# A change to a kernel

A Trainium2 kernel in raw Bass. Each change is traced through the code before it is run; then its result is given, and at the end why.

## The inputs

From the reference program:

~~~python
kernel_name = 'mk_seq_preln_d1_jaxref_r4_c6da50'
_drawn_inputs = setup_inputs
def setup_inputs(seed: int=0):
    np.random.seed(seed)
    _w = jnp.asarray
    def _L0_attn_setup():
        import jax, jax.numpy as jnp
        import numpy as np
        B, T, D = (4, 1024, 256)
        HD = 64
        H = D // HD
        C = 64
        key = jax.random.key(seed)
        k1, k2, k3 = jax.random.split(key, 3)
        out = jax.random.normal(k1, (B, T, D), jnp.float32)
        W_write = jax.random.normal(k2, (D, D), jnp.float32) * 0.03
        W_read = jax.random.normal(k3, (D, D), jnp.float32) * 0.03
        decay = jnp.full((H,), 4.6, jnp.float32)
        log_alpha = jnp.log(jnp.full((H,), 0.03, jnp.float32))
        return {'out': out, 'W_write': W_write, 'W_read': W_read, 'decay': decay, 'log_alpha': log_alpha}
    _L0_attn_in = _L0_attn_setup()
    def _L0_ffn_setup():
        import jax, jax.numpy as jnp
        import numpy as np
        NUM_EXPERTS = 8
        TOP_K = 2
        key = jax.random.key(seed)
        ks = jax.random.split(key, 6)
        B, S, D, F = (2, 512, 256, 1024)
        E = NUM_EXPERTS
        sd = 1.0 / np.sqrt(D)
        sf = 1.0 / np.sqrt(F)
        return {'x': jax.random.normal(ks[0], (B, S, D), dtype=jnp.float32), 'gate_w': jax.random.normal(ks[1], (E, D), dtype=jnp.float32) * sd, 'w1': jax.random.uniform(ks[2], (F, E, D), dtype=jnp.float32, minval=-sd, maxval=sd), 'b1': jax.random.uniform(ks[3], (E, F), dtype=jnp.float32, minval=-sd, maxval=sd), 'w2': jax.random.uniform(ks[4], (D, E, F), dtype=jnp.float32, minval=-sf, maxval=sf), 'b2': jax.random.uniform(ks[5], (E, D), dtype=jnp.float32, minval=-sf, maxval=sf)}
    _L0_ffn_in = _L0_ffn_setup()
    _d = {'L0_attn_out': _L0_attn_in['out'], 'L0_attn_W_write': _L0_attn_in['W_write'], 'L0_attn_W_read': _L0_attn_in['W_read'], 'L0_attn_decay': _L0_attn_in['decay'], 'L0_attn_log_alpha': _L0_attn_in['log_alpha'], 'L0_ffn_gate_w': _L0_ffn_in['gate_w'], 'L0_ffn_w1': _L0_ffn_in['w1'], 'L0_ffn_b1': _L0_ffn_in['b1'], 'L0_ffn_w2': _L0_ffn_in['w2'], 'L0_ffn_b2': _L0_ffn_in['b2']}
    _x0 = _d['L0_attn_out']
    _d['L0_attn_out'] = jax.random.normal(jax.random.fold_in(jax.random.key(seed), 1), (2, 2048, 256), dtype=_x0.dtype)
    del _x0
    return _d
def setup_inputs(seed=0):
    import zlib
    import numpy as np
    out = dict(_drawn_inputs(seed))
    spreads = {'L0_attn_decay': (4.599999904632568, 0.2), 'L0_attn_log_alpha': (-3.5065579414367676, 0.2)}
    factors = {'L0_ffn_b1': 8.0, 'L0_ffn_b2': 8.0}
    for name, (base, spread) in spreads.items():
        noise = np.random.default_rng([zlib.crc32(name.encode()), seed]).standard_normal(out[name].shape)
        drawn = base * np.exp(spread * noise) if base else spread * noise
        out[name] = jnp.asarray(drawn.astype(out[name].dtype))
    for name, factor in factors.items():
        out[name] = (out[name] * factor).astype(out[name].dtype)
    return out
~~~

## The kernel

This version passes the check below. Parts that the changes do not touch are left out, as marked.

~~~python
from contextlib import ExitStack
import numpy as np
import concourse.bass as bass
from concourse import mybir
F32 = mybir.dt.float32
F16 = mybir.dt.float16
BF16 = mybir.dt.bfloat16
I32 = mybir.dt.int32
U32 = mybir.dt.uint32
ALU = mybir.AluOpType
ACT = mybir.ActivationFunctionType
AX = mybir.AxisListType
P = 128
B, T, D = 2, 2048, 256
H, HD = 4, 64
E, F = 8, 1024
KD = D // P
MF = F // P
NCH = T // P
TOK = B * T
EPS = 1e-5
TILE = 256
SQ = 32
NQ = P // SQ
CAP = TILE + TOK
HALF = TILE // 2
NW = -(-(2 * TOK - E * (TILE - 1)) // TILE)
NN = (2 * TOK - NW * TILE + E * (HALF - 1)) // HALF
NT = NW + NN
ROW = D + E + 1
# ... lines 31 to 36 left out
LAG = 5
ROWS = 4
# ... lines 39 to 59 stand in the diff
def constants():
    c = np.zeros((P, NCONST), np.float32)
    p = np.arange(P)[:, None]
    f = np.arange(P)[None, :]
    def put(name, value):
        a, w = CONST[name]
        c[:, a:a + w] = value
# ... lines 67 to 75 left out
    put("padtoken", TOK + 2 * p + np.arange(2)[None, :])
    put("padrow", (E - 1) * CAP + 2 * p + np.arange(2)[None, :])
    put("place", P * np.arange(2)[None, :] + p)
# ... lines 79 to 85 stand in the diff
        def sb(name, shape, dt=F32):
            return ctx.enter_context(nc.sbuf_tensor(name, shape, dt))
        def sem(name):
            return ctx.enter_context(nc.semaphore(name))
# ... lines 90 to 94 left out
        def const_of(name, rows=P):
            a, w = CONST[name]
            return consts[0:rows, a:a + w]
        ident = const_of("ident")
        before = const_of("before")
        before16 = sb("before16", [P, P], BF16)
        ones16 = sb("ones16", [P, P], BF16)
# ... lines 102 to 114 left out
        warm = sb("warm", [P, 1])
        zcol = sb("zcol", [P, B * KD, 1])
        base = sb("base", [P, E])
# ... lines 118 to 124 stand in the diff
        zrow = compare[:, 0:2 * D]
        tab_i = sb("tab_i", [P, 2 * NT], I32)
        tile_row_i = tab_i[:, 0:NT]
        tile_exp_i = tab_i[:, NT:2 * NT]
# ... lines 129 to 135 left out
        at = [0]
# ... lines 137 to 154 left out
        row = row_words.rearrange("p (s b w) -> p s b w", s=ROWS, b=2)
        ww_words = row_words[:, 0:KD * D]
        end_one = at[0]
        at[0] = 0
# ... lines 159 to 162 left out
        h_hi = carve(4 * TILE).bitcast(F16).rearrange("p (s w) -> p s w", s=4)
# ... lines 164 to 174 left out
        by_batch = lambda v: v.rearrange("p (b e) -> p b e", b=B)
# ... lines 176 to 182 left out
        logit = by_batch(small(B * E))
        top = by_batch(small(B * 8))
        top_at = by_batch(small(B * 8, U32))
        shifted = by_batch(small(B * E))
        masked = by_batch(small(B * E))
        esum, rsum = small(B), small(B)
        slot_i = small(ROWS * B * 2, I32).rearrange("p (s w) -> p s w", s=ROWS)
        slots = by_batch(small(B * E))
        assert small_at[0] <= 188
# ... lines 192 to 197 stand in the diff
        ps_mT = psum[:, 1, :].rearrange("p (b k t) -> p b k t", b=2, k=KD)
        ps_rank = psum[:, 7, 0:B * E].rearrange("p (b e) -> p b e", b=B)
        ps_total = psum[:, 7, B * E:B * E + E]
# ... lines 201 to 208 left out
        const_in = sem("const_in")
        decay_in = sem("decay_in")
        proj_in = sem("proj_in")
        read_in = sem("read_in")
        gate_in = sem("gate_in")
        setup_act = sem("setup_act")
        setup_dve = sem("setup_dve")
# ... lines 216 to 218 left out
        row_out = [sem(f"row_out{s}") for s in range(ROWS)]
        x1_out = [sem(f"x1_out{s}") for s in range(2)]
        zrow_out = sem("zrow_out")
        S = {n: sem(n) for n in (
# ... lines 223 to 229 left out
        early_done = sem("early_done")
        wide_done = sem("wide_done")
        half_done = sem("half_done")
        table_step = sem("table_step")
        pad_out = sem("pad_out")
        padrow_done = sem("padrow_done")
        pad_sent = sem("pad_sent")
        b2_in = [sem(f"b2_in{s}") for s in range(2)]
        tile_ld = [sem(f"tile_ld{s}") for s in range(4)]
        rows_ld = [sem(f"rows_ld{s}") for s in range(2)]
        S2 = {n: sem(n) for n in ("gate_done", "turned_done", "thi_done", "tlo_done", "prep_done", "h_ps", "act_done", "hhi_done", "split_done", "l2_done", "ylow_done", "ybias_done",
                                  "yout_done")}
        added = sem("added")
        block = ctx.enter_context(nc.Block())
        def active(n, lag):
            return 0 <= n - lag < NCH
        def reached(eng, name, n):
            if n >= 0:
                eng.wait_ge(S[name], n + 1)
# ... lines 249 to 251 left out
        def scattered(eng, m):
            if m >= 0:
                eng.wait_ge(row_out[m % ROWS], 64 * (m // ROWS + 1))
# ... lines 255 to 271 left out
        def came(eng, name, i):
            if i >= 0:
                eng.wait_ge(S2[name], i + 1)
# ... lines 275 to 286 left out
        def _(sp):
# ... lines 288 to 302 left out
            def step(n):
# ... lines 304 to 368 left out
        def _(pool):
# ... lines 370 to 377 left out
            def step(n):
                par = n % 2
                for lag, moments, ve, rs, shift, got, mid, end, last, used, ago in (
# ... lines 381 to 384 left out
                    if active(n, lag):
# ... lines 386 to 393 left out
                        pool.tensor_tensor(shift, shift, rs, ALU.mult).then_inc(S[last], 1)
                if active(n, 5):
# ... lines 396 to 398 left out
                    for b in range(B):
                        for k in range(2):
                            at_bk = slot_i[:, m % ROWS, 2 * b + k:2 * b + k + 1]
                            pool.indirect_dma_start(
                                out=sent, out_offset=bass.IndirectOffsetOnAxis(ap=at_bk, axis=0),
                                in_=row[:, m % ROWS, b, :], in_offset=None).then_inc(row_out[m % ROWS], 16)
                if n == 2:
# ... lines 406 to 408 left out
                    for c in range(2):
                        pool.indirect_dma_start(
# ... lines 411 to 418 stand in the diff
                    pool.wait_ge(x1_out[1], 16 * 5)
                if i == NE:
                    stored(pool)
                in_tile(pool, i)
                if i > 0:
                    pool.wait_ge(added, 16 * UNIT[i])
                for u in units(i):
                    came(pool, "ybias_done", u)
                    at_u = tile_in[:, u % 8, E:E + 1].bitcast(I32)
# ... lines 428 to 434 stand in the diff
        def _(a):
            for src, dst in ((decay, gam), (log_alpha, alphas)):
                a.dma_start(dst[:, 0:H], src.rearrange("(a h) -> a h", a=1).to_broadcast([P, H])).then_inc(decay_in, 16)
            a.wait_ge(decay_in, 32)
            a.activation(gam[:], gam[:], ACT.Exp, scale=-1.0).then_inc(setup_act, 1)
# ... lines 440 to 443 left out
            a.activation(decayK[:], lng[:, 0:H], ACT.Exp, scale=const_of("left")).then_inc(setup_act, 1)
# ... lines 445 to 448 left out
            a.activation(decayC[:], lng[:, H:H + KD], ACT.Exp, scale=float(P)).then_inc(setup_act, 1)
# ... lines 450 to 454 left out
            def split_high(j):
                a.wait_ge(w_in[j % 4], 16 * (j // 4 + 1))
                reached(a, "wlo_done", j - AHEAD)
                a.activation(halves[:, j * 2 * PIECE:j * 2 * PIECE + PIECE], weights[:, (j + AHEAD) * PIECE:(j + AHEAD + 1) * PIECE],
                             ACT.Copy, scale=WSCALE).then_inc(S["whi_done"], 1)
            def normed_transposed(m):
                reached(a, "mT_ps", m)
                reached(a, "logit_ps", m - 1)
                a.activation(xmT.rearrange("p b k t -> p (b k t)"), ps_mT.rearrange("p b k t -> p (b k t)"),
                             ACT.Copy).then_inc(S["mT_done"], 1)
            def high_tile(i):
# ... lines 466 to 468 left out
                a.activation(turned[:, i % 2, 0, :, 0:n].rearrange("p k (g t) -> p k g t", t=SQ),
                             tileT[:, 0:KD * n].rearrange("p (g k t) -> p k g t", k=KD, t=SQ),
                             ACT.Copy).then_inc(S2["thi_done"], 1)
# ... lines 472 to 477 stand in the diff
                    a.wait_ge(setup_dve, 14)
                scattered(a, m - ROWS)
# ... lines 480 to 542 left out
            def step(n):
                if 1 < n <= NCH + 1:
                    last_column(n - 1)
                if active(n, 1):
                    chunk_high(n - 1)
                for j in splits(n)[0:1]:
                    split_high(j)
                if active(n, 1):
                    chunk_residual(n - 1)
                if active(n, 5):
                    exponential(n - 5)
                if 1 <= n < NCH:
                    chunk_keys(n - 1)
                for j in splits(n)[1:2] if len(splits(n)) > 2 else ():
                    split_high(j)
                if active(n, 2):
                    chunk_values(n - 2)
                if active(n, 4):
                    normed_transposed(n - 4)
                for j in splits(n)[2:] if len(splits(n)) > 2 else splits(n)[1:]:
                    split_high(j)
                if active(n, 0):
                    chunk_normalise(n)
                if n == NCH + 1:
# ... lines 567 to 572 stand in the diff
            chunk_high(1)
            a.wait_ge(setup_act, 6)
# ... lines 575 to 583 left out
            def gelu(g):
                i = GROUP_TILE[g]
                came(a, "h_ps", g)
                if g == GROUP[i]:
                    came(a, "prep_done", i)
                if g == 0:
                    reached(a, "read_ps", NCH - 1)
                    reached(a, "state_ps", NCH - 2)
                came(a, "split_done", g - 2)
                n = rows_of(i)
                per = 2 * TILE // n
                for m in range(per):
                    mm = per * (g - GROUP[i]) + m
                    last = a.activation(act[:, g % 2, m * n:(m + 1) * n], ps_h[:, g % 2, m * n:(m + 1) * n],
                                        ACT.Gelu_apprx_tanh, scale=1.0 / WSCALE, bias=b1_cur[:, i % 2, mm:mm + 1])
                last.then_inc(S2["act_done"], 1)
            def gated_bias(i):
                came(a, "prep_done", i)
                a.wait_ge(b2_in[i % 2], 16 * (i // 2 + 1))
                added_unit(a, UNIT[i + 1] - 5)
# ... lines 604 to 624 stand in the diff
                if g - 3 == GROUP[i + 1] - 2:
                    gated_bias(i)
        @block.vector
        def _(v):
            v.memset(ones16[:], 1.0).then_inc(setup_dve, 1)
            def split_low(j):
                reached(v, "whi_done", j)
                v.scalar_tensor_tensor(out=halves[:, j * 2 * PIECE + PIECE:(j + 1) * 2 * PIECE],
                                       in0=weights[:, (j + AHEAD) * PIECE:(j + AHEAD + 1) * PIECE], scalar=WSCALE,
                                       in1=halves[:, j * 2 * PIECE:j * 2 * PIECE + PIECE], op0=ALU.mult,
                                       op1=ALU.subtract).then_inc(S["wlo_done"], 1)
# ... lines 636 to 641 left out
            def largest(m):
                reached(v, "logit_done", m)
                for b in range(B):
# ... lines 645 to 651 stand in the diff
                last.then_inc(S["top_at_done"], 1)
            def choose(m):
                reached(v, "top_at_done", m)
                v.tensor_tensor(pick[:], const_of("experts").unsqueeze(1).unsqueeze(1).to_broadcast([P, B, 2, E]),
                                top_at[:, :, 0:2].unsqueeze(3).to_broadcast([P, B, 2, E]),
# ... lines 657 to 668 stand in the diff
                v.tensor_tensor(slots, ps_rank, base[:].unsqueeze(1).to_broadcast([P, B, E]),
                                ALU.add).then_inc(S["slots_done"], 1)
                reached(v, "esum_done", m)
                v.reciprocal(rsum, esum).then_inc(S["rsum_done"], 1)
                reached(v, "slots_done", m)
                v.tensor_tensor(base[:], ps_total, base[:], ALU.add).then_inc(S["base_done"], 1)
                v.tensor_tensor(picked[:], pick[:], slots.unsqueeze(2).to_broadcast([P, B, 2, E]),
                                ALU.mult).then_inc(S["picked_done"], 1)
                reached(v, "rsum_done", m)
                reached(v, "masked_done", m)
                scattered(v, m - ROWS)
                v.tensor_tensor(row[:, m % ROWS, :, D:D + E], masked, rsum.unsqueeze(2).to_broadcast([P, B, E]),
                                ALU.mult).then_inc(S["gates_done"], 1)
                v.tensor_copy(row[:, m % ROWS, :, ROW - 1].bitcast(I32),
                              token_i[:, 2 * m:2 * m + 2]).then_inc(S["token_done"], 1)
                reached(v, "picked_done", m)
                with nc.allow_low_precision(reason="whole numbers below 2**24"):
                    v.tensor_reduce(slot_i[:, m % ROWS], picked[:].rearrange("p b k e -> p (b k) e"), AX.X,
                                    ALU.add).then_inc(S["slot_i_done"], 1)
# ... lines 688 to 703 left out
            def logits(m):
                reached(v, "logit_ps", m)
                reached(v, "top_at_done", m - 1)
                v.tensor_copy(logit, ps_logit).then_inc(S["logit_done"], 1)
# ... lines 708 to 752 left out
            def step(n):
# ... lines 754 to 798 left out
            def link(ins):
                count[0] += 1
                ins.then_inc(table_step, 1)
# ... lines 802 to 813 stand in the diff
                link(v.tensor_reduce(ends, c4, AX.X, ALU.add))
            def early_count():
                reached(v, "base_done", NCH - LAG - 1)
# ... lines 817 to 823 stand in the diff
                c5 = cmp[:, 0:NE * E].rearrange("p (t e) -> p t e", t=NE)
                spread = ends.unsqueeze(1).to_broadcast([P, NE, E])
                link(v.tensor_tensor(c5, tileno.unsqueeze(2).to_broadcast([P, NE, E]), spread, ALU.is_ge))
                v.tensor_reduce(t_exp[:, t], c5, AX.X, ALU.add)
                v.tensor_tensor(spare, ends, tiles, ALU.subtract)
                c6 = cmp2[:, 0:NE * E].rearrange("p (t e) -> p t e", t=NE)
# ... lines 830 to 836 left out
                link(v.scalar_tensor_tensor(out=t_start[:, t], in0=t_off[:, t], scalar=float(TILE), in1=t_base[:, t],
                                            op0=ALU.mult, op1=ALU.add))
                v.scalar_tensor_tensor(out=firsts, in0=firsts, scalar=float(TILE), in1=const_of("region"),
                                       op0=ALU.mult, op1=ALU.add)
# ... lines 841 to 907 stand in the diff
                came(v, "act_done", GROUP[max(i - 1, 0)] - 1)
                v.tensor_copy(b1_cur[:, i % 2], b1T[:].rearrange("p e m -> p (e m)")[:, bass.ds(e * MF, MF)])
                in_tile(v, i)
                came(v, "yout_done", UNIT[i + 1] - 9)
                for u in units(i):
                    own = tile_in[:, u % 8, bass.ds(e, 1)]
# ... lines 914 to 920 stand in the diff
                came(v, "gate_done", i)
# ... lines 922 to 924 left out
                last.then_inc(S2["prep_done"], 1)
            def turn(i):
                v.wait_ge(rows_ld[i % 2], 16 * NQ * (i // 2 + 1))
                came(v, "tlo_done", i - 1)
                w = slice(0, KD * rows_of(i))
                v.transpose(tileT[:, w], tile_rows[:, i % 2, w]).then_inc(S2["turned_done"], 1)
            def low_tile(i):
                came(v, "thi_done", i)
                n = rows_of(i)
                view = lambda part: turned[:, i % 2, part, :, 0:n].rearrange("p k (g t) -> p k g t", t=SQ)
# ... lines 935 to 943 stand in the diff
            def finish(i):
                came(v, "yout_done", UNIT[i + 1] - 1)
                came(v, "l2_done", GROUP[i + 1] - 1)
                for u in units(i):
                    v.scalar_tensor_tensor(out=yout[:, u % 4], in0=ps_y[u % 4][:, 1],
                                           scalar=gate_scaled[:, u % 8:u % 8 + 1], in1=yout[:, u % 4], op0=ALU.mult,
                                           op1=ALU.add).then_inc(S2["ylow_done"], 1)
                for u in units(i):
                    came(v, "ylow_done", u)
                    v.scalar_tensor_tensor(out=yout[:, u % 4], in0=ps_y[u % 4][:, 0],
                                           scalar=gate_scaled[:, u % 8:u % 8 + 1], in1=yout[:, u % 4], op0=ALU.mult,
                                           op1=ALU.add).then_inc(S2["ybias_done"], 1)
            def forget():
                v.wait_ge(setup_act, 1)
                v.tensor_scalar(gam[:], gam[:], 1.0, None, ALU.add).then_inc(setup_dve, 1)
                v.wait_ge(setup_dve, 2)
                v.reciprocal(gam[:], gam[:]).then_inc(setup_dve, 1)
            def spread_heads():
                for got, table in ((1, alphas), (2, lng)):
                    v.wait_ge(setup_act, got)
                    for side in range(2):
                        rows = slice(side * HD, (side + 1) * HD)
# ... lines 966 to 1027 left out
            chunk_queries(1)
            for j in splits(2):
# ... lines 1030 to 1084 stand in the diff
            def keep_warm(times):
                for _ in range(times):
# ... lines 1087 to 1115 left out
            def rank(m):
                reached(pe, "mask_done", m)
                if m == 0:
                    pe.wait_ge(setup_dve, 18)
# ... lines 1120 to 1129 stand in the diff
                if m != 1:
                    reached(pe, "queries_done", m - 1)
# ... lines 1132 to 1159 left out
            def reads(m):
# ... lines 1161 to 1168 left out
                for b in range(B):
                    for k in range(KD):
                        for side in range(2):
                            h = 2 * k + side
                            pe.matmul(ps_read[side * HD:(side + 1) * HD, b, k], vals[:, b, h * HD:(h + 1) * HD],
                                      scores[:, b, side, k], start=(b == 0 and k == 0), stop=True,
                                      skip_group_check=True)
# ... lines 1176 to 1193 left out
            def step(n):
                if active(n, 1):
                    turn_chunk(n - 1)
                if active(n, 3):
                    project(n - 3)
                if active(n, 4):
                    turn_normed(n - 4)
                if active(n, 2):
                    values(n - 2)
                if active(n, 2):
                    weigh(n - 2)
                if active(n, 5):
                    rank(n - 5)
                if 2 <= n <= NCH:
                    states(n - 2)
                if active(n, 4):
                    score_experts(n - 4)
                if active(n, 2):
                    reads(n - 2)
# ... lines 1213 to 1225 left out
            def w2_of(e, m):
                both_halves = halves[:, bass.ds(e * EW + (2 * (2 + m // 4) * PIECE + m % 4 * D), 2 * PIECE)]
# ... lines 1228 to 1234 stand in the diff
                for n, e in enumerate(got):
                    e_of[i + n] = e
            def pair(f, z):
# ... lines 1238 to 1252 left out
                for r in range(4):
                    if f is not None:
# ... lines 1255 to 1260 left out
                        if r == 3:
                            last.then_inc(S2["h_ps"], 1)
                    if z is not None:
# ... lines 1264 to 1270 left out
                        at = slice(mm * cols + c * P, mm * cols + (c + 1) * P)
                        pe.matmul(to, h_hi[:, z % 4, at], w2_of(e_of[t], m), start=(m == 0), stop=(m == MF - 1),
                                  skip_group_check=True)
                        last = pe.matmul(to[:, 0], h_lo[:, z % 4, at], w2_of(e_of[t], m)[:, 0], start=False,
                                         stop=(m == MF - 1), skip_group_check=True)
# ... lines 1276 to 1297 stand in the diff
                pair(g if g < NG else None, g - 3)
def kernel(L0_attn_out, L0_attn_W_write, L0_attn_W_read, L0_attn_decay, L0_attn_log_alpha,
# ... lines 1300 to 1326 left out
~~~

## The check

Each version is built for the chip and then run in the instruction-level simulator with its race detector on. The run must end, and the outputs must be finite and agree with the reference within bounds. A version can fail by a data race, a semaphore race, a deadlock, NaN or inf, wrong values, a read of memory that it has not written, or a refusal by the build. The simulator fills memory that was never written with NaN and refuses most reads of bytes that still belong to an earlier tile. The race detector takes semaphore waits and drains, with what follows from them, as order. Queue order serves between TensorE's matmuls and transposes, except in the row-tile case below; on another engine it does not order a compute instruction's write after an earlier compute instruction's read, whatever the distance. It also counts as data races, when nothing orders them, two engines on one PSUM bank and 32-partition quadrant, reads included; two matmuls from different row tiles of one tiling mode into one bank and quadrant; and two Pool instructions in which different Q7 cores both read or both write the same 16 partitions, the cores being counted from each operand's start partition. A wait on an engine's compute instruction covers its earlier compute instructions. Most reads of SBUF or PSUM bytes last written under another tensor's name are refused, padding included.

## Change 1, to the kernel above

~~~diff
--- before.py
+++ after.py
@@ -39,21 +39,36 @@
 PACED = 5
 PIECES = (0, 0, 1, 3, 3, 3, 3, 3, 2, 2, 2, 2, 2, 2, 2, 2)
 assert sum(PIECES) == NPIECE
-NE = 4
+NE = 6
 NF = NW - NE
-WIDE = [i < NE or i == NT - 1 or (i % 2 == 0 and i != NT - 2) for i in range(NT)]
-assert NF == NN and sum(WIDE) == NW
+NX = max(NF, NN)
+LATE = NCH - 2
+HELPED = range(4, 20)
+WIDE = [i <= NE or i == NT - 1 or (i > NE + 2 and i % 2 == 1 and i < NT - 3) for i in range(NT)]
+assert sum(WIDE) == NW and sum(WIDE[:NE + 2]) == NE + 1
+LATE_WIDE = [i for i in range(NE, NT) if WIDE[i]]
+NARROW = [i for i in range(NE, NT) if not WIDE[i]]
 GROUP = [sum(4 if w else 2 for w in WIDE[:i]) for i in range(NT + 1)]
 UNIT = [sum(2 if w else 1 for w in WIDE[:i]) for i in range(NT + 1)]
 NG = GROUP[NT]
 GROUP_TILE = [i for i in range(NT) for _ in range(GROUP[i], GROUP[i + 1])]
 STARTS = {GROUP[i]: i for i in range(2, NT)}
 UNIT_TILE = [i for i in range(NT) for _ in range(UNIT[i], UNIT[i + 1])]
+def runs(places):
+    found, n = [], 0
+    while n < len(places):
+        stride = places[n + 1] - places[n] if n + 1 < len(places) else 1
+        k = n + 1
+        while k < len(places) and places[k] - places[k - 1] == stride:
+            k += 1
+        found.append((slice(places[n], places[k - 1] + 1, stride), slice(n, k)))
+        n = k
+    return found
 CONST = {}
 _at = 0
 for _name, _width in (("ident", P), ("before", P), ("gap", P), ("index", P), ("left", 1), ("experts", E),
                       ("region", E), ("token", 2 * NCH), ("padtoken", 2), ("padrow", 2), ("place", 2), ("step", TOK // TILE),
-                      ("half", TOK // HALF), ("upto", E * E), ("tile", NF)):
+                      ("half", TOK // HALF), ("upto", E * E), ("tile", NX)):
     CONST[_name] = (_at, _width)
     _at += _width
 NCONST = _at
@@ -79,7 +94,7 @@
     put("step", np.arange(TOK // TILE)[None, :] * TILE)
     put("upto", (np.arange(E)[None, :] <= np.arange(E)[:, None]).reshape(1, -1))
     put("half", np.arange(TOK // HALF)[None, :] * HALF)
-    put("tile", np.arange(NF)[None, :])
+    put("tile", np.arange(NX)[None, :])
     return c
 def build(nc, x, w_write, w_read, decay, log_alpha, gate_w, experts, b1, b2, const, out):
     with ExitStack() as ctx:
@@ -118,7 +133,7 @@
         token_i = sb("token_i", [P, 2 * NCH], I32)
         pad = sb("pad", [P, 2, ROW])
         padrow_i = sb("padrow_i", [P, 2], I32)
-        tab = sb("tab", [P, 4 * E + 9 * NF])
+        tab = sb("tab", [P, 4 * E + 9 * NX])
         spread_words = E * TOK // HALF
         compare = sb("compare", [P, 3 * spread_words])
         cmp, cmp2, cmp3 = (compare[:, n * spread_words:(n + 1) * spread_words] for n in range(3))
@@ -192,6 +207,13 @@
         pick = sb("pick", [P, B, 2, E])
         picked = sb("picked", [P, B, 2, E])
         mask = sb("mask", [P, B, E], BF16)
+        late_mask = sb("late_mask", [P, 2, B, E], BF16)
+        late_shifted = sb("late_shifted", [P, 2 * B * E])
+        late_masked = sb("late_masked", [P, 2, B, E])
+        late_esum = sb("late_esum", [P, 2 * B])
+        late_rsum = sb("late_rsum", [P, 2 * B])
+        mask_of = lambda m: mask[:] if m < LATE else late_mask[:, m - LATE]
+        shifted_of = lambda m: shifted if m < LATE else by_batch(late_shifted[:, (m - LATE) * B * E:(m - LATE + 1) * B * E])
         psum = ctx.enter_context(nc.psum_tensor("psum", [P, 8, 512], F32))
         ps_xT = psum[:, 0, :].rearrange("p (b k t) -> p b k t", b=2, k=KD)
         ps_xT_of = lambda m: ps_xT if m != 1 else ps_mT
@@ -411,8 +433,6 @@
                             out=sent, out_offset=bass.IndirectOffsetOnAxis(ap=padrow_i[:, c:c + 1], axis=0),
                             in_=pad[:, c, :], in_offset=None).then_inc(pad_sent, 16)
             stage_one(step, 0)
-            for n in range(NCH + 2, NCH + LAG):
-                step(n)
             def add(i):
                 if i == 0:
                     pool.wait_ge(x1_out[0], 16 * 6)
@@ -428,7 +448,11 @@
                     pool.indirect_dma_start(
                         out=out, out_offset=bass.IndirectOffsetOnAxis(ap=at_u, axis=0),
                         in_=yout[:, u % 4], in_offset=None, compute_op=ALU.add).then_inc(added, 16)
-            for i in range(NT):
+            step(NCH + 2)
+            step(NCH + 3)
+            add(0)
+            step(NCH + 4)
+            for i in range(1, NT):
                 add(i)
             pool.wait_ge(added, 16 * UNIT[NT])
         @block.scalar
@@ -472,6 +496,11 @@
             def exponential(m):
                 reached(a, "shifted_done", m)
                 a.activation(shifted, shifted, ACT.Exp).then_inc(S["exp_done"], 1)
+            def late_exponential():
+                reached(a, "shifted_done", NCH - 1)
+                a.activation(late_shifted[:], late_shifted[:], ACT.Exp).then_inc(S["exp_done"], 2)
+            def ready_gelu():
+                a.activation(warm[:], zcol[:, 0], ACT.Gelu_apprx_tanh)
             def normalise(m):
                 reached(a, "shift2_done", m)
                 if m < 2:
@@ -567,6 +596,8 @@
                     high_tile(0)
                 if active(n, 3):
                     normalise(n - 3)
+                if n == NCH + 1:
+                    exponential(NCH - 3)
                 if active(n, 2):
                     reads_high(n - 2)
             chunk_high(0)
@@ -604,21 +635,29 @@
                 for u in units(i):
                     a.activation(yout[:, u % 4], b2_cur[:, i % 2], ACT.Copy,
                                  scale=gate_cur[:, u % 8:u % 8 + 1]).then_inc(S2["yout_done"], 1)
-            exponential(NCH - 3)
+            def high_half(g):
+                came(a, "act_done", g)
+                came(a, "l2_done", g - 4)
+                a.activation(h_hi[:, g % 4], act[:, g % 2], ACT.Copy).then_inc(S2["hhi_done"], 1)
+            ready_gelu()
             gelu(0)
+            gelu(1)
             normed_transposed(NCH - 2)
-            gelu(1)
             high_tile(1)
             gelu(2)
             normalise(NCH - 1)
-            exponential(NCH - 2)
             gelu(3)
+            gelu(4)
             normed_transposed(NCH - 1)
-            gelu(4)
-            exponential(NCH - 1)
+            high_half(4)
             for g in range(5, NG + 3):
                 if g < NG:
                     gelu(g)
+                if g in HELPED:
+                    high_half(g)
+                if g == 6:
+                    late_exponential()
+                    ready_gelu()
                 if g + 3 in STARTS:
                     high_tile(STARTS[g + 3])
                 i = GROUP_TILE[g - 3]
@@ -645,7 +684,7 @@
                     last = v.max(top[:, b], logit[:, b])
                 last.then_inc(S["top_done"], 1)
                 reached(v, "top_done", m)
-                v.tensor_tensor(shifted, logit, top[:, :, 0:1].to_broadcast([P, B, E]),
+                v.tensor_tensor(shifted_of(m), logit, top[:, :, 0:1].to_broadcast([P, B, E]),
                                 ALU.subtract).then_inc(S["shifted_done"], 1)
                 for b in range(B):
                     last = v.max_index(top_at[:, b], top[:, b], logit[:, b])
@@ -657,12 +696,45 @@
                                 ALU.is_equal).then_inc(S["pick_done"], 1)
                 reached(v, "pick_done", m)
                 reached(v, "rank_ps", m - 1)
-                v.tensor_tensor(mask[:], pick[:, :, 0], pick[:, :, 1], ALU.add).then_inc(S["mask_done"], 1)
+                v.tensor_tensor(mask_of(m), pick[:, :, 0], pick[:, :, 1], ALU.add).then_inc(S["mask_done"], 1)
             def weigh_gates(m):
                 reached(v, "exp_done", m)
                 v.tensor_reduce(esum, shifted, AX.X, ALU.add).then_inc(S["esum_done"], 1)
                 reached(v, "mask_done", m)
                 v.tensor_tensor(masked, shifted, mask[:], ALU.mult).then_inc(S["masked_done"], 1)
+            def late_place(m):
+                reached(v, "rank_ps", m)
+                reached(v, "base_done", m - 1)
+                v.tensor_tensor(slots, ps_rank, base[:].unsqueeze(1).to_broadcast([P, B, E]),
+                                ALU.add).then_inc(S["slots_done"], 1)
+                scattered(v, m - ROWS)
+                v.tensor_copy(row[:, m % ROWS, :, ROW - 1].bitcast(I32),
+                              token_i[:, 2 * m:2 * m + 2]).then_inc(S["token_done"], 1)
+                reached(v, "slots_done", m)
+                v.tensor_tensor(base[:], ps_total, base[:], ALU.add).then_inc(S["base_done"], 1)
+                v.tensor_tensor(picked[:], pick[:], slots.unsqueeze(2).to_broadcast([P, B, 2, E]),
+                                ALU.mult).then_inc(S["picked_done"], 1)
+                reached(v, "picked_done", m)
+                with nc.allow_low_precision(reason="whole numbers below 2**24"):
+                    v.tensor_reduce(slot_i[:, m % ROWS], picked[:].rearrange("p b k e -> p (b k) e"), AX.X,
+                                    ALU.add).then_inc(S["slot_i_done"], 1)
+            def late_gates():
+                reached(v, "exp_done", NCH - 1)
+                reached(v, "mask_done", NCH - 1)
+                by_chunk = late_shifted[:].rearrange("p (c b e) -> p c b e", c=2, b=B)
+                v.tensor_reduce(late_esum[:], late_shifted[:].rearrange("p (c e) -> p c e", e=E), AX.X,
+                                ALU.add).then_inc(S["esum_done"], 2)
+                v.tensor_tensor(late_masked[:], by_chunk, late_mask[:], ALU.mult).then_inc(S["masked_done"], 2)
+                reached(v, "esum_done", NCH - 1)
+                v.reciprocal(late_rsum[:], late_esum[:]).then_inc(S["rsum_done"], 2)
+                reached(v, "rsum_done", NCH - 1)
+                reached(v, "masked_done", NCH - 1)
+                for m in (LATE, NCH - 1):
+                    scattered(v, m - ROWS)
+                    c = m - LATE
+                    v.tensor_tensor(row[:, m % ROWS, :, D:D + E], late_masked[:, c],
+                                    late_rsum[:, c * B:(c + 1) * B].unsqueeze(2).to_broadcast([P, B, E]),
+                                    ALU.mult).then_inc(S["gates_done"], 1)
             def place(m):
                 reached(v, "rank_ps", m)
                 reached(v, "base_done", m - 1)
@@ -802,12 +874,13 @@
                 v.wait_ge(table_step, count[0])
             tiles, ends, firsts, spare = (tab[:, i * E:(i + 1) * E] for i in range(4))
             t_shift, t_exp, t_begin, t_off, t_end, t_first, t_own, t_base, t_start = (
-                tab[:, 4 * E + i * NF:4 * E + (i + 1) * NF] for i in range(9))
-            def count_tiles(rows, steps, n):
+                tab[:, 4 * E + i * NX:4 * E + (i + 1) * NX] for i in range(9))
+            def count_full(rows, steps, n):
                 c3 = cmp[:, 0:E * n].rearrange("p (e j) -> p e j", e=E)
                 link(v.tensor_tensor(c3, rows.unsqueeze(2).to_broadcast([P, E, n]),
                                      const_of(steps).unsqueeze(1).to_broadcast([P, E, n]), ALU.is_gt))
                 link(v.tensor_reduce(tiles, c3, AX.X, ALU.add))
+            def count_up():
                 c4 = cmp[:, 0:E * E].rearrange("p (e j) -> p e j", e=E)
                 link(v.tensor_tensor(c4, tiles.unsqueeze(1).to_broadcast([P, E, E]),
                                      const_of("upto").rearrange("p (e j) -> p e j", e=E), ALU.mult))
@@ -817,7 +890,8 @@
                 v.wait_ge(zrow_out, 16)
                 link(v.scalar_tensor_tensor(out=spare, in0=base[:], scalar=float(1 - TILE), in1=const_of("region"),
                                             op0=ALU.add, op1=ALU.subtract))
-                count_tiles(spare, "step", TOK // TILE)
+                count_full(spare, "step", TOK // TILE)
+                count_up()
             def early_table():
                 t = slice(0, NE)
                 tileno = const_of("tile")[:, t]
@@ -841,67 +915,73 @@
                 v.tensor_copy(tile_exp_i[:, t], t_exp[:, t])
                 link(v.tensor_copy(tile_row_i[:, t], t_start[:, t]))
                 v.sem_inc(early_done, 1)
-            spread = lambda x: x.unsqueeze(1).to_broadcast([P, NF, E])
-            c5, c6, c7 = (c[:, 0:NF * E].rearrange("p (t e) -> p t e", e=E) for c in (cmp, cmp2, cmp3))
-            def count_wide():
+            w = slice(0, NF)
+            spread_w = lambda x: x.unsqueeze(1).to_broadcast([P, NF, E])
+            w5, w6, w7 = (c[:, 0:NF * E].rearrange("p (t e) -> p t e", e=E) for c in (cmp, cmp2, cmp3))
+            spread = lambda x: x.unsqueeze(1).to_broadcast([P, NN, E])
+            c5, c6, c7 = (c[:, 0:NN * E].rearrange("p (t e) -> p t e", e=E) for c in (cmp, cmp2, cmp3))
+            def rows_left():
                 reached(v, "base_done", NCH - 1)
                 link(v.tensor_tensor(spare, base[:], firsts, ALU.subtract))
                 link(v.tensor_scalar(spare, spare, float(1 - TILE), None, ALU.add))
-                count_tiles(spare, "step", TOK // TILE)
-            def table_wide():
-                tileno = const_of("tile")
-                link(v.tensor_tensor(c5, tileno.unsqueeze(2).to_broadcast([P, NF, E]), spread(ends), ALU.is_ge))
-                v.tensor_reduce(t_exp, c5, AX.X, ALU.add)
-                v.tensor_tensor(spare, ends, tiles, ALU.subtract)
-                v.scalar_tensor_tensor(out=c7, in0=c5, scalar=float(E * CAP), in1=spread(firsts), op0=ALU.mult,
+            def wide_owner():
+                tileno = const_of("tile")[:, w]
+                link(v.tensor_tensor(w5, tileno.unsqueeze(2).to_broadcast([P, NF, E]), spread_w(ends), ALU.is_ge))
+                v.tensor_reduce(t_exp[:, w], w5, AX.X, ALU.add)
+                link(v.tensor_tensor(spare, ends, tiles, ALU.subtract))
+            def wide_first():
+                v.scalar_tensor_tensor(out=w7, in0=w5, scalar=float(E * CAP), in1=spread_w(firsts), op0=ALU.mult,
                                        op1=ALU.add)
-                link(v.tensor_tensor(c6, c5, spread(ends), ALU.mult))
-                v.tensor_reduce(t_first, c7, AX.X, ALU.min)
+                link(v.tensor_tensor(w6, w5, spread_w(ends), ALU.mult))
+                link(v.tensor_reduce(t_first[:, w], w7, AX.X, ALU.min))
+            def wide_begin():
                 v.tensor_scalar(spare, spare, float(NF), None, ALU.min)
-                v.tensor_copy(tile_exp_i[:, NE:NT - 2:2], t_exp[:, 0:NF - 1])
-                v.tensor_copy(tile_exp_i[:, NT - 1:NT], t_exp[:, NF - 1:NF])
-                link(v.tensor_reduce(t_begin, c6, AX.X, ALU.max))
-                link(v.tensor_tensor(t_off, tileno, t_begin, ALU.subtract))
+                for at, n in runs(LATE_WIDE):
+                    v.tensor_copy(tile_exp_i[:, at], t_exp[:, n])
+                link(v.tensor_reduce(t_begin[:, w], w6, AX.X, ALU.max))
+            def wide_start():
+                link(v.tensor_tensor(t_off[:, w], const_of("tile")[:, w], t_begin[:, w], ALU.subtract))
                 v.tensor_scalar(tiles, ends, float(NF), None, ALU.min)
-                link(v.scalar_tensor_tensor(out=t_start, in0=t_off, scalar=float(TILE), in1=t_first, op0=ALU.mult,
-                                            op1=ALU.add))
+                link(v.scalar_tensor_tensor(out=t_start[:, w], in0=t_off[:, w], scalar=float(TILE), in1=t_first[:, w],
+                                            op0=ALU.mult, op1=ALU.add))
                 v.tensor_tensor(tiles, tiles, spare, ALU.subtract)
-                v.tensor_copy(tile_row_i[:, NE:NT - 2:2], t_start[:, 0:NF - 1])
-                link(v.tensor_copy(tile_row_i[:, NT - 1:NT], t_start[:, NF - 1:NF]))
+                for at, n in runs(LATE_WIDE):
+                    last = v.tensor_copy(tile_row_i[:, at], t_start[:, n])
+                link(last)
                 v.sem_inc(wide_done, 1)
-            def count_half():
+            def rows_over():
                 link(v.scalar_tensor_tensor(out=firsts, in0=tiles, scalar=float(TILE), in1=firsts, op0=ALU.mult,
                                             op1=ALU.add))
                 link(v.tensor_tensor(spare, base[:], firsts, ALU.subtract))
-                count_tiles(spare, "half", TOK // HALF)
-            def table_half():
-                tileno = const_of("tile")
-                link(v.tensor_tensor(c5, tileno.unsqueeze(2).to_broadcast([P, NF, E]), spread(ends), ALU.is_ge))
+            def half_owner():
+                link(v.tensor_tensor(c5, const_of("tile").unsqueeze(2).to_broadcast([P, NN, E]), spread(ends), ALU.is_ge))
                 v.tensor_reduce(t_exp, c5, AX.X, ALU.add)
-                v.scalar_tensor_tensor(out=c6, in0=c5, scalar=float(E * CAP), in1=spread(base[:]), op0=ALU.mult,
-                                       op1=ALU.add)
+                link(v.scalar_tensor_tensor(out=c6, in0=c5, scalar=float(E * CAP), in1=spread(base[:]), op0=ALU.mult,
+                                            op1=ALU.add))
+            def half_bounds():
                 link(v.scalar_tensor_tensor(out=c7, in0=c5, scalar=float(E * CAP), in1=spread(firsts), op0=ALU.mult,
                                             op1=ALU.add))
                 v.tensor_reduce(t_end, c6, AX.X, ALU.min)
-                v.tensor_reduce(t_first, c7, AX.X, ALU.min)
+                link(v.tensor_reduce(t_first, c7, AX.X, ALU.min))
+            def half_begin():
                 link(v.tensor_tensor(c5, c5, spread(ends), ALU.mult))
                 link(v.tensor_reduce(t_begin, c5, AX.X, ALU.max))
-            def place_half():
-                tileno = const_of("tile")
                 v.tensor_scalar(t_own, t_exp, float(E), None, ALU.is_lt)
+            def half_start():
                 v.tensor_scalar(t_base, t_first, float(HALF), None, ALU.add)
-                link(v.tensor_tensor(t_off, tileno, t_begin, ALU.subtract))
+                link(v.tensor_tensor(t_off, const_of("tile"), t_begin, ALU.subtract))
                 link(v.scalar_tensor_tensor(out=t_base, in0=t_off, scalar=float(HALF), in1=t_base, op0=ALU.mult,
                                             op1=ALU.add))
                 link(v.tensor_tensor(t_start, t_base, t_end, ALU.min))
+                link(v.tensor_scalar(t_exp, t_exp, float(E - 1), None, ALU.min))
+            def half_place():
                 v.tensor_tensor(t_shift, t_base, t_start, ALU.subtract)
                 link(v.scalar_tensor_tensor(out=t_start, in0=t_start, scalar=float(-HALF), in1=t_own, op0=ALU.add,
                                             op1=ALU.mult))
-                v.tensor_copy(tile_row_i[:, NE + 1:NT - 2:2], t_start[:, 0:NF - 1])
-                v.tensor_copy(tile_row_i[:, NT - 2:NT - 1], t_start[:, NF - 1:NF])
-                link(v.tensor_scalar(t_exp, t_exp, float(E - 1), None, ALU.min))
-                v.tensor_copy(tile_exp_i[:, NE + 1:NT - 2:2], t_exp[:, 0:NF - 1])
-                link(v.tensor_copy(tile_exp_i[:, NT - 2:NT - 1], t_exp[:, NF - 1:NF]))
+                for at, n in runs(NARROW):
+                    v.tensor_copy(tile_row_i[:, at], t_start[:, n])
+                    last = v.tensor_copy(tile_exp_i[:, at], t_exp[:, n])
+                link(last)
                 v.sem_inc(half_done, 1)
             def prepare(i):
                 e = v.value_load(tile_exp_i[0:1, i:i + 1], min_val=0, max_val=E - 1)
@@ -914,7 +994,7 @@
                     if WIDE[i]:
                         last = v.tensor_copy(gate_cur[:, u % 8:u % 8 + 1], own)
                     else:
-                        n = (i - NE) // 2
+                        n = NARROW.index(i)
                         last = v.scalar_tensor_tensor(out=gate_cur[:, u % 8:u % 8 + 1], in0=const_of("place")[:, 0:1],
                                                       scalar=t_shift[:, n:n + 1], in1=own, op0=ALU.is_ge, op1=ALU.mult)
                 last.then_inc(S2["gate_done"], 1)
@@ -935,9 +1015,10 @@
                 v.tensor_tensor(view(1), tileT[:, 0:KD * n].rearrange("p (g k t) -> p k g t", k=KD, t=SQ), view(0),
                                 ALU.subtract).then_inc(S2["tlo_done"], 1)
             def split(g):
-                came(v, "act_done", g)
-                came(v, "l2_done", g - 4)
-                v.tensor_copy(h_hi[:, g % 4], act[:, g % 2]).then_inc(S2["hhi_done"], 1)
+                if g not in HELPED:
+                    came(v, "act_done", g)
+                    came(v, "l2_done", g - 4)
+                    v.tensor_copy(h_hi[:, g % 4], act[:, g % 2]).then_inc(S2["hhi_done"], 1)
                 came(v, "hhi_done", g)
                 v.tensor_tensor(h_lo[:, g % 4], act[:, g % 2], h_hi[:, g % 4],
                                 ALU.subtract).then_inc(S2["split_done"], 1)
@@ -1030,55 +1111,75 @@
                 split_low(j)
             stage_one(step, 3)
             m = NCH - 3
-            turn(1)
             largest(m)
             choose(m)
             prepare(0)
             weigh_gates(m)
+            turn(1)
+            split(0)
+            split(1)
+            low_tile(1)
             residual(NCH - 1)
             residual_stats(NCH - 1)
             residual_moments(NCH - 1)
-            split(0)
             place(m)
-            low_tile(1)
             logits(m + 1)
             largest(m + 1)
             choose(m + 1)
-            split(1)
-            weigh_gates(m + 1)
+            split(2)
             prepare(1)
-            split(2)
-            place(m + 1)
             split(3)
-            logits(m + 2)
-            largest(m + 2)
-            choose(m + 2)
+            late_place(m + 1)
+            turn(2)
             split(4)
-            turn(2)
-            weigh_gates(m + 2)
-            place(m + 2)
             for g in range(5, NG + 3):
                 i = GROUP_TILE[g - 3]
                 if g - 3 == GROUP[i + 1] - 1:
                     finish(i)
                 if g < NG:
                     split(g)
+                if g == 5:
+                    logits(m + 2)
+                    largest(m + 2)
+                    choose(m + 2)
+                if g == 6:
+                    late_place(m + 2)
                 if g + 4 in STARTS:
                     turn(STARTS[g + 4])
                 if g + 3 in STARTS:
                     low_tile(STARTS[g + 3])
                 if g + 2 in STARTS:
                     prepare(STARTS[g + 2])
-                if g == 5:
-                    count_wide()
                 if g == 6:
-                    table_wide()
+                    late_gates()
+                if g == 7:
+                    rows_left()
+                    count_full(spare, "step", TOK // TILE)
                 if g == 8:
-                    count_half()
+                    count_up()
                 if g == 9:
-                    table_half()
+                    wide_owner()
                 if g == 10:
-                    place_half()
+                    wide_first()
+                if g == 11:
+                    wide_begin()
+                if g == 12:
+                    wide_start()
+                if g == 13:
+                    rows_over()
+                if g == 14:
+                    count_full(spare, "half", TOK // HALF)
+                if g == 15:
+                    count_up()
+                    half_owner()
+                if g == 16:
+                    half_bounds()
+                if g == 17:
+                    half_begin()
+                if g == 18:
+                    half_start()
+                if g == 19:
+                    half_place()
         @block.tensor
         def _(pe):
             three = [(k, x, w) for k in range(KD) for x, w in HIGH_LOW]
@@ -1120,10 +1221,10 @@
                 reached(pe, "x1_done", min(m + 2, NCH - 1))
                 if m > NCH - LAG:
                     reached(pe, "base_done", m - 1)
-                pe.matmul(ps_rank, before16[:], mask[:], start=True, stop=True)
-                pe.matmul(ps_rank[:, 1], ones16[:], mask[:, 0], start=False, stop=True, skip_group_check=True)
-                pe.matmul(ps_total, ones16[:], mask[:, 0], start=True, stop=False)
-                pe.matmul(ps_total, ones16[:], mask[:, 1], start=False, stop=True).then_inc(S["rank_ps"], 1)
+                pe.matmul(ps_rank, before16[:], mask_of(m), start=True, stop=True)
+                pe.matmul(ps_rank[:, 1], ones16[:], mask_of(m)[:, 0], start=False, stop=True, skip_group_check=True)
+                pe.matmul(ps_total, ones16[:], mask_of(m)[:, 0], start=True, stop=False)
+                pe.matmul(ps_total, ones16[:], mask_of(m)[:, 1], start=False, stop=True).then_inc(S["rank_ps"], 1)
             def turn_chunk(m):
                 s = m % 2
                 reached(pe, "xn_done", m)
@@ -1228,7 +1329,7 @@
                 return both_halves.rearrange("p (l c) -> p l c", l=2)[:, :, 0:D]
             e_of = {}
             def load_experts(i):
-                k = min(NE, NT - i)
+                k = NE if i == 0 else min(4, NT - i)
                 _, got = nc.values_load_multi_w_load_instructions(
                     tile_exp_i[0:1, i:i + k], engines=(mybir.EngineType.PE,), min_val=0, max_val=E - 1,
                     skip_runtime_bounds_check_because="the table holds a minimum with the last expert")
@@ -1276,22 +1377,23 @@
                         if r == 3:
                             last.then_inc(S2["l2_done"], 1)
             pair(0, None)
+            pair(1, None)
             turn_normed(NCH - 2)
             project(NCH - 1)
-            pair(1, None)
+            pair(2, None)
             rank(NCH - 3)
             score_experts(NCH - 2)
-            pair(2, None)
             pair(3, 0)
             rank(NCH - 2)
+            pair(4, 1)
             turn_normed(NCH - 1)
-            pair(4, 1)
+            pair(5, 2)
             score_experts(NCH - 1)
-            pair(5, 2)
+            pair(6, 3)
             rank(NCH - 1)
-            for g in range(6, NG + 3):
+            for g in range(7, NG + 3):
                 i = GROUP_TILE[min(g, NG - 1)]
-                if g < NG and (i + 1) % NE == 0 and i + 1 < NT and g == GROUP[i + 1] - 1:
+                if g < NG and (i + 1 - NE) % 4 == 0 and NE <= i + 1 < NT and g == GROUP[i + 1] - 1:
                     if i + 1 == NE:
                         pe.wait_ge(half_done, 1)
                     load_experts(i + 1)
~~~

### Trace

1. Hunks in order.
 - Constants: NE 4→6, NF=NW-NE, NX, LATE=14, HELPED=4..19, a new WIDE, `runs`, and the "tile" constant now NX wide.
 - `tab` is sized by NX. New SBUF: late_mask, late_shifted, late_masked, late_esum, late_rsum.
 - Pool: add(0) moves between step(19) and step(20).
 - Scalar: late_exponential, ready_gelu, exponential(13) moved into step 17, high_half for g in HELPED, gelu(1) earlier.
 - Vector: mask_of/shifted_of, late_place, late_gates, the tables cut into pieces at g=7..19, `split` skipping its high copy for HELPED, a new tail order.
 - Tensor: rank reads mask_of(m), load_experts takes 6 then 4, and pairs move ahead of turn_normed, project, score_experts and rank.

2. Constants. NW = ceil((8192-2040)/256) = 25. NN = (8192-6400+1016)//128 = 21. So NT=46, NF=19 and NX=21. WIDE holds 0..6, 9,11,..,41 and 45: 7+17+1 = 25, so both assertions hold. LATE_WIDE is 6,9,11,..,41,45, which is 19 = NF. NARROW is 7,8,10,..,42,43,44, which is 21 = NN.

3. `runs(LATE_WIDE)`: the first stride is 3, giving slice(6,10,3) with n 0..1. Next is 11..41 by 2 with n 2..17, then 45 with n 18. `runs(NARROW)`: (7,9,1), (10,43,2), (43,45,1). Every entry is covered once, and `NARROW.index(i)` agrees with the half table.

4. Are six early full tiles certain? Chunks 0..10 give 11*512 = 5632 rows. (5632-2040)/256 is above 14, so yes. `spread_words` is 8*32 = 256 words against NX*E = 168, so compare has room.

5. load_experts. The first call loads 6. The next is at i+1=6, g=GROUP[6]-1=23, after `pe.wait_ge(half_done, 1)`; Vector raises it at g=19. Later calls load 6..9 and so on, with the final one min(4, 46-i). Vector reaches turn(6) at g=20 and prepare(6) at g=22, after the wide table at g=12. The SP gather waits are left out.

6. Late gates. exp_done receives 14 increments for m=0..13, then one of 2, giving 16, and `reached(v, "exp_done", NCH - 1)` wants 16. esum, masked and rsum likewise move from 14 to 16. late_shifted is written for chunks 14 and 15 by `largest`, and late_exponential waits shifted_done 16, so both halves are written. late_mask is written by choose(14) and choose(15), each covered by mask_done before rank reads it. gates_done gets two single increments. The counts close.

7. Reuse of `pick` now that weigh_gates(14) is gone: mask 14 reads pick and choose(15) rewrites it. late_place(14) waits rank_ps 14 (behind mask_done 14) and picked_done 14 before choose(15). Both reads are covered.

8. Pool: step(19) scatters chunk 14 and needs its gates from late_gates at g=6. add(0) needs finish(0), also at g=6, which precedes late_gates. finish(0) waits yout_done (gated_bias(0), Scalar g=5) and l2_done 3 (pair(6,3), which needs no scatter of chunk 14 or later). No cycle appears in printed lines.

9. rank(15) needs choose(15) at Vector g=5. That needs score_experts(15) after pair(5,2), which needs normed_transposed(15) after gelu(4). gelu(4) needs split_done 2 and prep_done 1, both issued earlier on Vector. The chain has no printed cycle.

10. Scalar in step 17: exponential(13) now precedes reads_high(15). It waits shifted_done 14, raised by Vector's largest(13) after its stage_one. Could Vector's step(17) wait for reads_high(15)? Lines 754 to 798, the body of Vector's step, are left out. If a low part of the reads is formed there from Scalar's high part, this is a cycle. It stays open.

11. split(0) and split(1) now run before residual(15), so h_hi and h_lo are written earlier relative to project(15). The stage-one layout under them is left out, so an overlap cannot be shown. split(0) still waits act_done 0, and gelu(0) waits read_ps 15 and state_ps 14.

12. hhi_done now has two producers. Vector raises it for g=0..3 by `v.tensor_copy(h_hi[:, g % 4], act[:, g % 2]).then_inc(S2["hhi_done"], 1)`. Scalar raises it for g=4..19 in high_half. In split(3) Vector increments, then waits `came(v, "hhi_done", g)`, which is value 4. Must Scalar's increment for g=4 come after Vector's fourth?
 - Scalar before high_half(4): gelu(4) waits h_ps 5, prep_done 2 and split_done 3 (that is, group 2). high_half waits act_done 5 and l2_done 1.
 - Vector's order is split(2), prepare(1), split(3). So prep_done for tile 1 and split_done for group 2 both precede split(3).
 - l2_done 1 is pair(3,0), which consumes split group 0.
 - normed_transposed(15) waits mT_ps for 15 and logit_ps for 14. Tensor reaches turn_normed(15) after pair(4,1), whose z=1 consumes split group 1, and after rank(14), which needs mask_done 14 from choose(14), again before split(2).
 - normalise(15) hangs on residual_moments(15) and Pool's shift, earlier still.
 No printed wait puts split(3) before high_half(4).

13. Consequence: with hhi_done at 3, Scalar's copy of group 4 can make it 4 while Vector's copy of group 3 is unfinished. Vector's wait for 4 then passes, and h_lo slot 3 would be formed from h_hi slot 3 before that copy lands. The Trainium skill states that the DRAIN after each VectorE op does not make a same-engine read-after-write safe, so this wait matters. A wait that either of two engines' increments can meet, when nothing orders the one after the other or after the wait, is a semaphore race whatever the usual timing.

14. Other ends of the hand-over. For g=5, gelu(5) waits split_done 4 (group 3), so later Scalar increments are behind it. At g=20 Vector increments after having waited for 20 in split(19), so that end closes. h_hi slot 0 at g=4 is protected by l2_done 1, behind split group 0. Only the 3→4 hand-over is open.

15. Banks: rank waits x1_done, which suggests project's result shares bank 7 with rank; pair(1) ahead of project(15) then hits no shared bank. Definitions of ps_h and ps_y are left out, so no fault can be shown.

16. Ranking: the hhi_done hand-over at groups 3 and 4 follows from printed lines and has no ordering edge. The step-17 cycle is possible and would come earlier, but rests on an unseen body. The forecast is a semaphore race on hhi_done.

Verdict before the run: it fails with a semaphore race (chance of passing: 14 in 100).

### Result

The version failed with a semaphore race.

~~~text
SemaphoreRace: Activation (I-4495) increments semaphore 195:hhi_done from 4 to 5 and is not ordered after DVE (I-6824)'s wait for it >= 4, which can be met by DVE (I-6822) (incremented it to 4) and also by this update: on hardware the wait may pass after either.
~~~

## Trying a fix

Steps 12 and 13 found it: Activation (I-4495) is `high_half(4)`, taking hhi_done from 4 to 5; DVE (I-6822) and (I-6824) are the copy and the wait of `split(3)`. The repair must order only this first hand-over, so Scalar waits for split_done of group 3 there.

~~~diff
--- before.py
+++ after.py
@@ -650,4 +650,5 @@
             gelu(4)
             normed_transposed(NCH - 1)
+            came(a, "split_done", HELPED[0] - 1)
             high_half(4)
             for g in range(5, NG + 3):
~~~

The split_done increment of group 3 follows Vector's wait for hhi_done 4, so Scalar's first increment now comes after that wait. Later ones follow on Scalar, and Vector's return at group 20 follows its wait for 20. `split(3)` needs nothing that Scalar issues after `high_half(4)`, so no cycle is visible. A second fault, in the left-out SP gathers, the stage-one layout or the retimed tables, remains the main risk. Chance of passing: 66 in 100.

The patched version passed the check.

The pass confirms the 3→4 hand-over as the fault and shows no second one in this check; the patched version was not run on a chip. The patch cures it: Scalar's first copy waits for `split(3)`'s subtraction, giving up their overlap and keeping the rest of the change. That is slightly more order than needed, since `came(a, "hhi_done", HELPED[0] - 1)` there would order it after the counted increments. No other printed place needs mending.

## Why change 1 failed

The message names the missing order after the wait. Before the change, Vector alone raised hhi_done in the printed code. A chip can be harmed: if the wait passes early, h_lo is formed from an h_hi copy still in flight, and the Trainium skill's Vector engine page reports such stale reads. That interleaving was not run.

The trace in hindsight. The forecast was right. Step 12 decided it by listing what Scalar has waited for before high_half(4); step 13 gave the consequence, and step 14 rightly confined the open hand-over to 3→4, the only one that the patched version orders anew.

Step 10's possible cycle rested on the left-out body of Vector's step. The patched version keeps that order and ran to the end, so there is no such cycle. Step 11 (the stage-one layout under h_hi) and step 15 (a bank guess from an x1_done wait) also rested on left-out lines; the patched version keeps those orders, which settles them for this check only.

To carry over. When part of a loop's copies moves to another engine, check at each hand-over whether the new engine's increment is ordered after the earlier waits on the shared semaphore, or after the increments they count; if it is neither, add a wait at that hand-over that supplies the order.
